# Extra Pool-engine work in the gather-issue loop of the second layer, with a small SBUF tensor to hold its result

A Trainium2 kernel in raw Bass, reviewed for correctness before it was run.

## The reference

~~~python
import numpy as np
import jax
import jax.numpy as jnp
def _softmax(x, axis=-1):
    return jax.nn.softmax(x, axis=axis)
def _gelu(x):
    return jax.nn.gelu(x, approximate=True)
def _silu(x):
    return jax.nn.silu(x)
def _sigmoid(x):
    return jax.nn.sigmoid(x)
def _layernorm(x, axis=-1, eps=1e-5):
    m = jnp.mean(x, axis=axis, keepdims=True)
    v = jnp.var(x, axis=axis, keepdims=True)
    return (x - m) / jnp.sqrt(v + eps)
def _scatter_add(tgt, idx, src, axis=0):
    return tgt.at[idx].add(src)
def _segment_sum(src, seg, n):
    return jax.ops.segment_sum(src, seg, n)
kernel_name = 'mk_conv_preact_d2_conv_nchw256_f6e5a5'
def setup_inputs(seed: int = 0):
    np.random.seed(seed)
    _w = jnp.asarray
    def _rec_inputs():
        import jax
        import jax.numpy as jnp
        _gk = jax.random.key(seed)
        x = -0.0006537 + 1.001 * jax.random.normal(jax.random.fold_in(_gk, 1), (1, 256, 96, 96), jnp.float32)
        return x
    x = _rec_inputs()
    def _L0_conv_setup():
        import jax, jax.numpy as jnp
        import numpy as np
        CUTOFF = 0.05
        def _freq_filter(x_chw, filter_type):
            x = jax.lax.stop_gradient(x_chw)
            C, H, W = x.shape
            a = jnp.abs(x)
            mn = a.min(axis=(1, 2), keepdims=True)
            ptp = a.max(axis=(1, 2), keepdims=True) - mn
            q = jnp.floor(255.0 * (a - mn) / ptp)
            f = jnp.fft.fftshift(jnp.fft.fft2(q), axes=(-2, -1))
            crow, ccol = (H // 2, W // 2)
            dr, dc = (int(CUTOFF * crow), int(CUTOFF * ccol))
            m = jnp.zeros((H, W), dtype=q.dtype)
            m = m.at[crow - dr:crow + dr, ccol - dc:ccol + dc].set(1.0)
            if filter_type == 'low_pass':
                m = 1.0 - m
            out = jnp.abs(jnp.fft.ifft2(jnp.fft.ifftshift(f * m, axes=(-2, -1))))
            return out.astype(x_chw.dtype)
        def _conv1x1(x, w, b):
            return jnp.einsum('oc,bchw->bohw', w, x) + b[None, :, None, None]
        key = jax.random.key(seed)
        ks = jax.random.split(key, 7)
        B, C, H, W = (1, 256, 96, 96)
        fuse = jax.random.normal(ks[0], (B, C, H, W), dtype=jnp.float32)
        s = 1.0 / np.sqrt(C)
        Wq = jax.random.normal(ks[1], (C, C), dtype=jnp.float32) * s
        bq = jax.random.normal(ks[2], (C,), dtype=jnp.float32) * 0.01
        Wk = jax.random.normal(ks[3], (C, C), dtype=jnp.float32) * s
        bk = jax.random.normal(ks[4], (C,), dtype=jnp.float32) * 0.01
        Wv = jax.random.normal(ks[5], (C, C), dtype=jnp.float32) * s
        bv = jax.random.normal(ks[6], (C,), dtype=jnp.float32) * 0.01
        return {'fuse': fuse, 'Wq': Wq, 'bq': bq, 'Wk': Wk, 'bk': bk, 'Wv': Wv, 'bv': bv}
    _L0_conv_all = _L0_conv_setup()
    _L0_conv_in = {k: v for k, v in _L0_conv_all.items() if k in ('Wq', 'bq', 'Wk', 'bk', 'Wv', 'bv', )}
    del _L0_conv_all
    def _L1_conv_setup():
        import jax, jax.numpy as jnp
        import numpy as np
        K = 4
        def grid_sample_bilinear_zeros(img, grid):
            b, c, H, W = img.shape
            h, w = (grid.shape[1], grid.shape[2])
            ix = (grid[..., 0] + 1.0) * (W * 0.5) - 0.5
            iy = (grid[..., 1] + 1.0) * (H * 0.5) - 0.5
            x0 = jnp.floor(ix)
            y0 = jnp.floor(iy)
            wx1 = ix - x0
            wx0 = 1.0 - wx1
            wy1 = iy - y0
            wy0 = 1.0 - wy1
            x0i = x0.astype(jnp.int32)
            y0i = y0.astype(jnp.int32)
            x1i = x0i + 1
            y1i = y0i + 1
            imgf = img.reshape(b, c, H * W)
            N = h * w
            def gather(xi, yi, wgt):
                valid = (xi >= 0) & (xi < W) & (yi >= 0) & (yi < H)
                xc = jnp.clip(xi, 0, W - 1)
                yc = jnp.clip(yi, 0, H - 1)
                idx = (yc * W + xc).reshape(b, 1, N)
                g = jnp.take_along_axis(imgf, jnp.broadcast_to(idx, (b, c, N)), axis=2)
                wv = (wgt * valid.astype(img.dtype)).reshape(b, 1, N)
                return g * wv
            out = gather(x0i, y0i, wx0 * wy0) + gather(x1i, y0i, wx1 * wy0) + gather(x0i, y1i, wx0 * wy1) + gather(x1i, y1i, wx1 * wy1)
            return out.reshape(b, c, h, w)
        key = jax.random.key(seed)
        ks = jax.random.split(key, 8)
        b, c, h, w = (8, 256, 96, 96)
        out_ch = 256
        x = jax.random.normal(ks[0], (b, c, h, w), dtype=jnp.float32)
        Wc = jax.random.normal(ks[1], (out_ch, c), dtype=jnp.float32) * 0.02
        bc = jax.random.normal(ks[2], (out_ch,), dtype=jnp.float32) * 0.02
        Woff = jax.random.normal(ks[3], (K, 2, c), dtype=jnp.float32) * 0.02
        boff = jax.random.normal(ks[4], (K, 2), dtype=jnp.float32) * 0.02
        Wwt = jax.random.normal(ks[5], (K, c), dtype=jnp.float32) * 0.02
        bwt = jax.random.normal(ks[6], (K,), dtype=jnp.float32) * 0.02
        return {'x': x, 'Wc': Wc, 'bc': bc, 'Woff': Woff, 'boff': boff, 'Wwt': Wwt, 'bwt': bwt}
    _L1_conv_all = _L1_conv_setup()
    _L1_conv_in = {k: v for k, v in _L1_conv_all.items() if k in ('Wc', 'bc', 'Woff', 'boff', 'Wwt', 'bwt', )}
    del _L1_conv_all
    return {
        "x": x,
        "L0_conv_Wq": _L0_conv_in["Wq"],
        "L0_conv_bq": _L0_conv_in["bq"],
        "L0_conv_Wk": _L0_conv_in["Wk"],
        "L0_conv_bk": _L0_conv_in["bk"],
        "L0_conv_Wv": _L0_conv_in["Wv"],
        "L0_conv_bv": _L0_conv_in["bv"],
        "L1_conv_Wc": _L1_conv_in["Wc"],
        "L1_conv_bc": _L1_conv_in["bc"],
        "L1_conv_Woff": _L1_conv_in["Woff"],
        "L1_conv_boff": _L1_conv_in["boff"],
        "L1_conv_Wwt": _L1_conv_in["Wwt"],
        "L1_conv_bwt": _L1_conv_in["bwt"],
    }
def reference(x, L0_conv_Wq, L0_conv_bq, L0_conv_Wk, L0_conv_bk, L0_conv_Wv, L0_conv_bv, L1_conv_Wc, L1_conv_bc, L1_conv_Woff, L1_conv_boff, L1_conv_Wwt, L1_conv_bwt):
    import jax
    import jax.numpy as jnp
    def _L0_conv_ref(fuse, Wq, bq, Wk, bk, Wv, bv):
        import jax, jax.numpy as jnp
        import numpy as np
        CUTOFF = 0.05
        def _freq_filter(x_chw, filter_type):
            x = jax.lax.stop_gradient(x_chw)
            C, H, W = x.shape
            a = jnp.abs(x)
            mn = a.min(axis=(1, 2), keepdims=True)
            ptp = a.max(axis=(1, 2), keepdims=True) - mn
            q = jnp.floor(255.0 * (a - mn) / ptp)
            f = jnp.fft.fftshift(jnp.fft.fft2(q), axes=(-2, -1))
            crow, ccol = (H // 2, W // 2)
            dr, dc = (int(CUTOFF * crow), int(CUTOFF * ccol))
            m = jnp.zeros((H, W), dtype=q.dtype)
            m = m.at[crow - dr:crow + dr, ccol - dc:ccol + dc].set(1.0)
            if filter_type == 'low_pass':
                m = 1.0 - m
            out = jnp.abs(jnp.fft.ifft2(jnp.fft.ifftshift(f * m, axes=(-2, -1))))
            return out.astype(x_chw.dtype)
        def _conv1x1(x, w, b):
            return jnp.einsum('oc,bchw->bohw', w, x) + b[None, :, None, None]
        B, C, H, W = fuse.shape
        scale = 1.0 / C ** 0.5
        FQ = jnp.broadcast_to(_freq_filter(fuse[0], 'high_pass'), fuse.shape)
        FK = jnp.broadcast_to(_freq_filter(fuse[0], 'low_pass'), fuse.shape)
        fuse_Query = _conv1x1(FQ, Wq, bq).reshape(B, C, H * W)
        fuse_Q_mask = fuse_Query.reshape(B * H, C * W)
        fuse_Query_t = jnp.transpose(fuse_Query, (0, 2, 1))
        fuse_Key = _conv1x1(FK, Wk, bk).reshape(B, C, H * W)
        Fuse_Q_mask = jnp.max(fuse_Q_mask, axis=0, keepdims=True)
        mask_KQ = jnp.einsum('bnc,bcm->bnm', fuse_Query_t, fuse_Key) * scale
        mask_KQ = jax.nn.softmax(mask_KQ, axis=0)
        mask_KQ = jnp.max(mask_KQ, axis=1)
        mask_KQ = mask_KQ.reshape(-1, W)
        mask_KQ = jnp.max(mask_KQ, axis=-1, keepdims=True)
        mask = (mask_KQ @ Fuse_Q_mask).reshape(B, C, H, W)
        fuse_Value = _conv1x1(fuse, Wv, bv)
        return fuse_Value + fuse_Value * mask
    def _L1_conv_ref(x, Wc, bc, Woff, boff, Wwt, bwt):
        import jax, jax.numpy as jnp
        import numpy as np
        K = 4
        def grid_sample_bilinear_zeros(img, grid):
            b, c, H, W = img.shape
            h, w = (grid.shape[1], grid.shape[2])
            ix = (grid[..., 0] + 1.0) * (W * 0.5) - 0.5
            iy = (grid[..., 1] + 1.0) * (H * 0.5) - 0.5
            x0 = jnp.floor(ix)
            y0 = jnp.floor(iy)
            wx1 = ix - x0
            wx0 = 1.0 - wx1
            wy1 = iy - y0
            wy0 = 1.0 - wy1
            x0i = x0.astype(jnp.int32)
            y0i = y0.astype(jnp.int32)
            x1i = x0i + 1
            y1i = y0i + 1
            imgf = img.reshape(b, c, H * W)
            N = h * w
            def gather(xi, yi, wgt):
                valid = (xi >= 0) & (xi < W) & (yi >= 0) & (yi < H)
                xc = jnp.clip(xi, 0, W - 1)
                yc = jnp.clip(yi, 0, H - 1)
                idx = (yc * W + xc).reshape(b, 1, N)
                g = jnp.take_along_axis(imgf, jnp.broadcast_to(idx, (b, c, N)), axis=2)
                wv = (wgt * valid.astype(img.dtype)).reshape(b, 1, N)
                return g * wv
            out = gather(x0i, y0i, wx0 * wy0) + gather(x1i, y0i, wx1 * wy0) + gather(x0i, y1i, wx0 * wy1) + gather(x1i, y1i, wx1 * wy1)
            return out.reshape(b, c, h, w)
        b, c, h, w = x.shape
        proj = jnp.einsum('bchw,oc->bohw', x, Wc) + bc[None, :, None, None]
        flows = jnp.einsum('bchw,koc->kbohw', x, Woff) + boff[:, None, :, None, None]
        flows = jnp.transpose(flows, (0, 1, 3, 4, 2))
        logits = jnp.einsum('bchw,kc->bkhw', x, Wwt) + bwt[None, :, None, None]
        weights = jax.nn.softmax(logits, axis=1)
        gy, gx = jnp.meshgrid(jnp.arange(h, dtype=x.dtype), jnp.arange(w, dtype=x.dtype), indexing='ij')
        base = jnp.stack((gx, gy), axis=-1)
        vgrid = base[None, None] + flows
        vx = 2.0 * vgrid[..., 0] / max(w - 1, 1) - 1.0
        vy = 2.0 * vgrid[..., 1] / max(h - 1, 1) - 1.0
        vgrid_scaled = jnp.stack((vx, vy), axis=-1)
        feats = jax.vmap(lambda g: grid_sample_bilinear_zeros(proj, g))(vgrid_scaled)
        out = jnp.einsum('kbohw,bkhw->bohw', feats, weights)
        return out
    def _gn(v, G=32, eps=1e-5):
        B_, C_, H_, W_ = v.shape
        g = v.reshape(B_, G, C_ // G, H_, W_)
        m = jnp.mean(g, axis=(2, 3, 4), keepdims=True)
        s = jnp.var(g, axis=(2, 3, 4), keepdims=True)
        return ((g - m) / jnp.sqrt(s + eps)).reshape(v.shape)
    def _ln_c(v, eps=1e-6):
        m = jnp.mean(v, axis=1, keepdims=True)
        s = jnp.var(v, axis=1, keepdims=True)
        return (v - m) / jnp.sqrt(s + eps)
    def _ln_t(v, eps=1e-5):
        m = jnp.mean(v, axis=-1, keepdims=True)
        s = jnp.var(v, axis=-1, keepdims=True)
        return (v - m) / jnp.sqrt(s + eps)
    def _to_tokens(v):
        B_, C_, H_, W_ = v.shape
        return v.reshape(B_, C_, H_ * W_).transpose(0, 2, 1)
    def _from_tokens(t, like):
        B_, C_, H_, W_ = like.shape
        return t.transpose(0, 2, 1).reshape(B_, C_, H_, W_)
    x = x + _L0_conv_ref(_gn(x), L0_conv_Wq, L0_conv_bq, L0_conv_Wk, L0_conv_bk, L0_conv_Wv, L0_conv_bv)
    x = x + _L1_conv_ref(_gn(x), L1_conv_Wc, L1_conv_bc, L1_conv_Woff, L1_conv_boff, L1_conv_Wwt, L1_conv_bwt)
    return x
_drawn_inputs = setup_inputs
def setup_inputs(seed=0):
    import zlib
    import numpy as np
    out = dict(_drawn_inputs(seed))
    spreads = {}
    factors = {'L0_conv_bq': 200.0,
     'L0_conv_bv': 5.404,
     'L1_conv_Wc': 37.951,
     'L1_conv_bc': 200.0,
     'L1_conv_Woff': 38.835,
     'L1_conv_boff': 64.0,
     'L1_conv_Wwt': 49.393,
     'L1_conv_bwt': 200.0}
    for name, (base, spread) in spreads.items():
        noise = np.random.default_rng([zlib.crc32(name.encode()), seed]).standard_normal(out[name].shape)
        drawn = base * np.exp(spread * noise) if base else spread * noise
        out[name] = jnp.asarray(drawn.astype(out[name].dtype))
    for name, factor in factors.items():
        out[name] = (out[name] * factor).astype(out[name].dtype)
    return out
~~~

## The kernel before

This version passed the check below.

Parts that the change does not touch are left out, as marked.

~~~python
import itertools
from contextlib import ExitStack
import numpy as np
import concourse.bass as bass
from concourse import mybir
F32 = mybir.dt.float32
BF16 = mybir.dt.bfloat16
F32R = mybir.dt.float32r
U32 = mybir.dt.uint32
ALU = mybir.AluOpType
ACT = mybir.ActivationFunctionType
AX_X = mybir.AxisListType.X
ds = bass.ds
P = 128
C, H, W = 256, 96, 96
HW = H * W
CB = C // P
NT = HW // P
GROUPS = 32
PER_GROUP = C // GROUPS
EPS = 1e-5
HEADS = 4
NFLOW = 3 * HEADS
NPROJ = C + NFLOW
LEVELS = 255.0
ROUND = 1.5 * 2.0 ** 23
CHUNK = 512
NCH = HW // CHUNK
QCH = 768
NQ = HW // QCH
QT = QCH // P
CUT = int(0.05 * (H // 2))
SPLITS = 3
ROWS = 32
STACK = SPLITS * ROWS
BLOCKS = 8
THIRD = HW // 3
THIRD_TILES = THIRD // P
# ... lines 39 to 96 left out
def build(nc, x, WqT, bq, WvT, bv, WpT, bp, out):
# ... lines 98 to 101 left out
    table = nc.dram_tensor("table", (HW + W, 2 * C), F32, kind="Internal").ap()
    with ExitStack() as ctx:
        def sb(name, shape, dt=F32):
            return ctx.enter_context(nc.sbuf_tensor(name, shape, dt))
        def sem(name):
            return ctx.enter_context(nc.semaphore(name))
        ps = ctx.enter_context(nc.psum_tensor("ps", [P, 8, CHUNK], F32))
# ... lines 109 to 138 left out
        with ExitStack() as c0:
            def sb0(name, shape, dt=F32):
                return c0.enter_context(nc.sbuf_tensor(name, shape, dt))
# ... lines 142 to 158 left out
            def synthesis(n):
                nc.gpsimd.dma_start(syn_ring[n % 2], k_["syn"][:, columns(n)]).then_inc(syn_landed[n % 2], 16)
            with ExitStack() as c1:
                def sb1(name, shape, dt=F32):
                    return c1.enter_context(nc.sbuf_tensor(name, shape, dt))
# ... lines 164 to 176 left out
                PIECES = [[3] * 6, [3] * 5 + [2, 1]]
# ... lines 178 to 207 left out
                PRE_CHUNKS = NQ
                AHEAD = 6
                EXTRA = 2
                PRE = CB * PRE_CHUNKS + EXTRA
                FOURS = NQ // 4
                assert NCH - PRE_CHUNKS == CB * FOURS
                with nc.Block(no_gpsimd_drain=True) as block:
# ... lines 215 to 239 left out
                    def _(dve):
                        V = nc.vector
# ... lines 242 to 336 left out
                        for u in range(2):
                            q_out(CB * NQ - 2 + u, u)
                    @block.gpsimd
                    def _(pool):
                        G = nc.gpsimd
# ... lines 342 to 362 left out
                        for t in range(CB):
                            pool.wait_ge(scale_ready, t + 1)
                            with pool.Fori(0, NQ // 2) as j:
                                for u in range(2):
# ... lines 367 to 369 left out
                                    pool.sem_inc(a_seen, 1)
                                    nc.gpsimd.tensor_scalar(t_ring[u][:, :], a_ring[u][:, :], column("less_mn")[:, t:t + 1],
                                                            column("sc")[:, t:t + 1], ALU.add, ALU.mult).then_inc(abs_free, 1)
                    @block.scalar
                    def _(act):
                        S = nc.scalar
# ... lines 376 to 421 left out
                    def _(pe):
                        T = nc.tensor
# ... lines 424 to 482 left out
                                pe.wait_ge(v_free, n)
                            h, kb = i // 2, i % 2
                            m = T.matmul(ps[:, 4, h * (CHUNK // 2):(h + 1) * (CHUNK // 2)], wvs[:, kb, 0:P],
                                         xs[:, kb, ds(chunk * CHUNK + h * (CHUNK // 2), CHUNK // 2)], start=kb == 0, stop=kb == 1)
                            if i == 3:
                                m.then_inc(v_psum, 1)
                        def four_steps(t, j, last=False):
                            for i in range(4):
                                u = i % 2
                                n = j * 4 + (t * NQ + i)
                                if not (last and i == 3):
                                    turn(n + 1, 1 - u)
                                v_quarter(j + (PRE + t * FOURS), j + (PRE_CHUNKS + t * FOURS), i)
                                pe.wait_ge(qt_ready, n + 1)
                                for k in range(QT):
                                    m = T.matmul(coef_psum(t), ana[:, ds(j * (4 * QT) + (i * QT + k), 1), :]
                                                 .rearrange("p a n -> p (a n)"),
                                                 qt_ring[u][:, k, :], start=False, stop=False, skip_group_check=True)
                                m.then_inc(qt_free, 1)
                        def coef_psum(t):
                            return ps[:, 6, t * P:(t + 1) * P]
                        def nothing(t, start):
                            T.matmul(coef_psum(t), mask[:, 0:P], mask[:, 0:P], start=start, stop=not start, skip_group_check=True)
                        pe.wait_ge(cst_ready, 5)
                        pe.wait_ge(bq_landed, 16 * 9)
                        turn(0, 0)
                        for t in range(CB):
                            nothing(t, True)
                            with pe.Fori(0, FOURS - (t == CB - 1)) as j:
                                four_steps(t, j)
                            if t == CB - 1:
                                four_steps(t, FOURS - 1, last=True)
                            nothing(t, False)
            with ExitStack() as c3:
                SLOTS = 3
                stage_all = sb0("stage", [P, SLOTS, 4 * C])
                stage = [[stage_all[:, i, h * 2 * C:(h + 1) * 2 * C].rearrange("p (a c) -> p a c", a=2) for h in range(2)]
                         for i in range(SLOTS)]
                stats = sb0("stats1", [P, CB, NCH, 6])
                ones_row = sb0("ones_row", [P, P])
                bias_row = sb0("bias_row", [P, NPROJ])
                grid = sb0("grid", [P, NT, NFLOW])
                zeros = sb0("zeros", [W, C])[:, :]
                ROUNDS = NCH // 3
                TPC = CHUNK // P
                LAG = 4
                def chunk_of(n):
                    return n % 3 * ROUNDS + n // 3
                with ExitStack() as c2:
                    def sb2(name, shape, dt=F32):
                        return c2.enter_context(nc.sbuf_tensor(name, shape, dt))
                    stack = sb2("stack", [STACK, 2, C], F32R)
                    sq_ring = [sb2(f"sq_ring{i}", [P, CHUNK]) for i in range(2)]
                    coef = sb2("coef", [STACK, C])
                    s2_ring = [[sb2(f"s2_ring{i}{c}", [P, CHUNK]) for c in range(CB)] for i in range(2)]
                    row_max = [sb2(f"row_max{i}", [P, 3, TPC, BLOCKS]) for i in range(2)]
                    bias_q = sb2("bias_q", [P, 2 * C])
                    m_f = sb2("m_f", [P, TPC, BLOCKS])
                    m_r = sb2("m_r", [P, TPC, BLOCKS])
                    m_p = sb2("m_p", [P, TPC, SPLITS, BLOCKS], BF16)
                coef_ready = sem("coef_ready")
                summed = sem("summed")
                stack_ready = sem("stack_ready")
                late_v_psum = sem("late_v_psum")
                late_v_out = sem("late_v_out")
                parts_ready = sem("parts_ready")
                sq_ready = sem("sq_ready")
                s2_ready = sem("s2_ready")
                root_ready = sem("root_ready")
                bias_psum = sem("bias_psum")
                bias_kept = sem("bias_kept")
                bias_filled = sem("bias_filled")
                second_filled = sem("second_filled")
                q_ready = sem("q_ready")
                max_done = sem("max_done")
                m_folded = sem("m_folded")
                m_ready = sem("m_ready")
                m_turned = sem("m_turned")
                mask_ready = sem("mask_ready")
                mask_psum = sem("mask_psum")
                y_ready = sem("y_ready")
                x1_ready = sem("x1_ready")
                stats1_done = sem("stats1_done")
                x1_turned = sem("x1_turned")
                stage_ready = sem("stage_ready")
                zeros_ready = sem("zeros_ready")
                stored = [sem(f"stored{i}") for i in range(SLOTS)]
                edges_stored = sem("edges_stored")
                EARLY_V = [(14, 5), (15, 7)]
                STEP_V = [(16, 6), (17, 7)]
                LATE_V = EARLY_V + STEP_V
                def late_v_of(n):
                    return max(0, chunk_of(n) - LATE_V[0][0] + 1)
                def no_mask_in(n):
                    return n % 3 > 0
                def spread_bank(n):
                    return 7 if n < NCH - LAG else n - (NCH - LAG)
                def sb3(name, shape, dt=F32):
                    return c3.enter_context(nc.sbuf_tensor(name, shape, dt))
                QUAD = 4 * C
                FLOWS = slice(C, C + 2 * HEADS)
                HEADS_COLS = slice(C, NPROJ)
                PAIRS = NT // 2
                LAST = PAIRS - 1
                BY_HEAD = ((3, 3, 2, 2), (3, 2, 2, 2), (3, 3, 3, 3), (3, 3, 3, 2))
                def kind(t):
                    return t % 2 + (2 if t >= NT - 2 else 0)
                ON_DVE = [[(k, q) for k in range(HEADS) for q in range(n[k])] for n in BY_HEAD]
                ON_PE = [[(k, q) for k in range(HEADS) for q in range(4) if (k, q) not in mine] for mine in ON_DVE]
                ND = [len(mine) for mine in ON_DVE]
                NP = [len(mine) for mine in ON_PE]
                HALF = 5
                TURNS = []
                for t in range(NT + 1):
                    rest = [(t - 1, n) for n in range(HALF, ND[kind(t - 1)])] if t > 0 else []
                    first = [(t, n) for n in range(HALF)] if t < NT else []
                    both = itertools.zip_longest(rest, first)
                    TURNS.append([a for two in both for a in two if a is not None])
                PLACE = {a: i for i, a in enumerate(itertools.chain(*TURNS))}
                SIZES = [1, 3, 8] + [12] * 5
                MOST = max(SIZES)
                FIRST = [sum(SIZES[:g]) for g in range(len(SIZES))]
                assert sum(SIZES) == NT
                GROUP_OF = [g for g, n in enumerate(SIZES) for _ in range(n)]
                UP_FRONT = 3
                FLOWS_AHEAD = 20
                weights = sb3("weights", [P, NT, HEADS, 4])
                wsum = sb3("wsum", [P, NT])
                index = sb3("index", [P, NT, HEADS], U32)
                wps = sb3("wps", [P, CB, NPROJ])
                mg_wide = sb3("mg_wide", [P, CB, P])
                first_x = late_first[:, :].rearrange("p (c n) -> p c n", c=CB)
                bias = sb3("bias", [P, C])
                pos = sb3("pos", [P, MOST, NFLOW])
                low = sb3("low", [P, MOST, 2 * HEADS])
                base = sb3("base", [P, MOST, 2 * HEADS])
                off = sb3("off", [P, MOST, 2 * HEADS])
                row = sb3("row", [P, MOST, HEADS])
                tent = sb3("tent", [P, 2, MOST, 2 * HEADS])
                top = sb3("top", [P, MOST])
                expo = sb3("expo", [P, MOST, HEADS])
                total = sb3("total", [P, MOST])
                share = sb3("share", [P, MOST])
                wy = sb3("wy", [P, 2, MOST, HEADS])
                FEWER = (slice(0, 119), slice(119, P))
                ON_FEWER = range(4, LAST, 5)
                DIAGS = 4
                assert max(NP) < 8
                v_flat = v[:, :, :].rearrange("p c n -> p (c n)")
                places = [v_flat[:, i * QUAD:(i + 1) * QUAD] for i in range(CB * HW // QUAD)]
                places += [stage_all[:, i, :] for i in range(2)]
                RING = 4
                assert len(places) == DIAGS + RING * HEADS
                def place_of(t, k):
                    return DIAGS + t % RING * HEADS + k
                def use_of(t):
                    return t // RING + 1
                ROLLED = (FIRST[5] - FLOWS_AHEAD) // 2
                NO_FLOWS = (NT - FLOWS_AHEAD) // 2
                assert (ROLLED - FIRST[4] // 2 + FLOWS_AHEAD // 2) % (MOST // 2) == 0 and ROLLED % 2 == 0 and NO_FLOWS % 2 == 0
                ahead = [sb3(f"ahead{i}", [P, CB, 2 * P])[:, :, :] for i in range(2)]
                ahead_ready = sem("ahead_ready")
                diag = [[a[:, n * P:(n + 1) * P] for n in range(max(NP))] for a in places[:DIAGS]]
                diag_sum = [a[:, 7 * P:8 * P] for a in places[:DIAGS]]
                sums = [wq[:, :, :], wvs[:, :, :]]
                sample = [pick_mask[:, :].rearrange("p (c n) -> p c n", c=CB), sb3("sample1", [P, CB, 2 * P])[:, :, :]]
                grid_landed = sem("grid_landed")
                mean1_in = sem("mean1_in")
                mean1_out = sem("mean1_out")
                var1_in = sem("var1_in")
                var1_out = sem("var1_out")
                first_ready = sem("first_ready")
                grid_ready = sem("grid_ready")
                std1_out = sem("std1_out")
                wide_ready = sem("wide_ready")
                wps_ready = sem("wps_ready")
                bias_row_ready = sem("bias_row_ready")
                bias_out = sem("bias_out")
                bias_ready = sem("bias_ready1")
                flow_psum = sem("flow_psum")
                flow_taken = sem("flow_taken")
                off_ready = sem("off_ready")
                index_ready = sem("index_ready")
                dist_ready = sem("dist_ready")
                tent_ready = sem("tent_ready")
                expo_in = sem("expo_in")
                expo_out = sem("expo_out")
                weights_ready = sem("weights_ready")
                landed = {i: sem(f"landed{i}") for i in range(DIAGS, len(places))}
                added = sem("added")
                diag_ready = sem("diag_ready")
                sum_ready = sem("sum_ready")
                used = sem("used")
                joined = sem("joined")
                turned = sem("turned")
                sample_ready = sem("sample_ready")
                projected = sem("projected")
                out_ready = sem("out_ready")
                written = sem("written")
                PE_SUM, DVE_SUM, TURNED, PROJECT = (0, 1), 2, (3, 4), (5, 6)
                LAST_TURNED, LAST_PROJECT = (TURNED[LAST % 2], PE_SUM[0]), (PROJECT[LAST % 2], 7)
                def flow_bank(g):
                    return (1, 4, 5)[g] if g < UP_FRONT else 7
                def added_by(t, n):
                    return PLACE[t, n] + 1
                def last_of_head(t, k):
                    return max(n for n, (head, _) in enumerate(ON_DVE[kind(t)]) if head == k)
                def diags_by(t):
                    return sum(NP[kind(i)] for i in range(t + 1))
                def used_by(t, k):
                    return t * HEADS + k + 1
                with nc.Block(no_gpsimd_drain=True) as block:
                    @block.sync
                    def _(sp):
                        sp.wait_ge(parts_ready, 2)
                        sp.dma_start(bias_row[:, :], bp.rearrange("(a n) -> a n", a=1).broadcast_to([P, NPROJ])).then_inc(grid_landed, 16)
                        sp.dma_start(grid[:, :, :], k_["grid"]).then_inc(grid_landed, 16)
                        sp.wait_ge(zeros_ready, 1)
                        sp.dma_start(table[0:W, 0:C], zeros).then_inc(edges_stored, 16)
                        sp.dma_start(table[HW:HW + W, C:2 * C], zeros).then_inc(edges_stored, 16)
                        def store(n):
                            u = n % SLOTS
                            for h in range(2):
                                sp.wait_ge(stage_ready, 2 * n + h + 1)
                                r = chunk_of(n) * CHUNK + h * 2 * P
                                sp.dma_start(table[r + W:r + W + 2 * P, 0:C].rearrange("(a p) c -> p a c", p=P),
                                             stage[u][h]).then_inc(stored[u], 16)
                                sp.dma_start(table[r:r + 2 * P, C:2 * C].rearrange("(a p) c -> p a c", p=P),
                                             stage[u][h]).then_inc(stored[u], 16)
                        for n in range(NCH):
                            store(n)
                        for p in range(LAST):
                            sp.wait_ge(out_ready, p + 1)
                            here = slice(p * 2 * P, (p + 1) * 2 * P)
                            for rows in FEWER if p in ON_FEWER else (slice(0, P),):
                                sp.dma_start(out_c[rows, :, here], xs[rows, :, here]).then_inc(written, 16)
                        for i in range(2):
                            sp.wait_ge(out_ready, LAST + 1 + i)
                            here = slice((NT - 2 + i) * P, (NT - 1 + i) * P)
                            sp.dma_start(out_c[:, :, here], xs[:, :, here]).then_inc(written, 16)
                        sp.wait_ge(written, 16 * (PAIRS + 1 + len(ON_FEWER) * (len(FEWER) - 1)))
                    @block.gpsimd
                    def _(pool):
                        nc.gpsimd.memset(zeros, 0.0).then_inc(zeros_ready, 1)
                        def biased_grid():
                            pool.wait_ge(grid_landed, 32)
                            nc.gpsimd.tensor_scalar(bias_row[:, FLOWS], bias_row[:, FLOWS], W / (W - 1.0), 0.0, ALU.mult, ALU.add) \
                                .then_inc(bias_row_ready, 1)
                            pool.wait_ge(bias_row_ready, 1)
                            nc.gpsimd.tensor_tensor(grid[:, :, :], grid[:, :, :],
                                                    bias_row[:, None, HEADS_COLS].broadcast_to([P, NT, NFLOW]), ALU.add) \
                                .then_inc(grid_ready, 1)
                        for n in range(NCH + LAG):
                            if n + 2 < NCH:
                                pool.wait_ge(parts_ready, 2 * n + 2)
                                synthesis(n + 2)
                            if n == 2:
                                biased_grid()
                            if n < LAG:
                                continue
                            pool.wait_ge(y_ready, n - LAG + 1)
                            here = columns(n - LAG)
                            for cb in range(CB):
                                nc.gpsimd.tensor_tensor(xs[:, cb, here], xs[:, cb, here], v[:, cb, here], ALU.add) \
                                    .then_inc(x1_ready, 1)
                        for u in range(len(stored)):
                            pool.wait_ge(stored[u], 64 * (NCH // len(stored)))
                        pool.wait_ge(edges_stored, 32)
                        for t in range(NT):
                            if t in FIRST:
                                pool.wait_ge(index_ready, GROUP_OF[t] + 1)
                            for k in range(HEADS):
                                a = place_of(t, k)
                                if t >= RING:
                                    pool.wait_ge(added, added_by(t - RING, last_of_head(t - RING, k)))
                                    pool.wait_ge(used, used_by(t - RING, k))
                                nc.gpsimd.indirect_dma_start(places[a], None, table,
                                                             bass.IndirectOffsetOnAxis(ap=index[:, t, k:k + 1], axis=0)) \
                                    .then_inc(landed[a], 16)
                    @block.vector
                    def _(dve):
                        V = nc.vector
                        V.tensor_copy(coef[:, :], ps[0:STACK, 6, 0:CB * P]).then_inc(coef_ready, 1)
                        dve.wait_ge(summed, 1)
                        both = ps[0:STACK, 4, :].rearrange("p (a n) -> p a n", a=2)
                        link(dve, V.tensor_copy(stack[:, :, :], both))
                        r = slice(2 * ROWS, STACK)
                        V.tensor_tensor(stack[r, :, :], both[r, :, :], stack[r, :, :].bitcast(F32), ALU.subtract) \
                            .then_inc(stack_ready, 1)
                        def square_sums(n):
                            for cb in range(CB):
                                dve.wait_ge(sq_ready, 2 * n + cb + 1)
                                if n >= 2:
                                    dve.wait_ge(q_ready, 2 * (n - 2) + 2)
                                V.tensor_tensor(s2_ring[n % 2][cb][:, :], sq_ring[cb][:, :], ps[:, 2 * cb + 1, :],
                                                ALU.add).then_inc(s2_ready, 1)
                        def maxima(n, h):
                            dve.wait_ge(q_ready, 2 * n + h + 1)
                            if n >= 6:
                                dve.wait_ge(m_folded, 4 * (n // 3 - 1))
                            V.tensor_reduce(row_max[n // 3 % 2][:, n % 3, 2 * h:2 * h + 2, :],
                                            ps[:, 4 + h, :].rearrange("p (t g r) -> p t r g", t=2, r=BLOCKS), AX_X, ALU.max) \
                                .then_inc(max_done, 1)
                        def fold(r):
                            dve.wait_ge(max_done, 6 * (r + 1))
                            if r > 0:
                                dve.wait_ge(m_turned, r)
                            part = [row_max[r % 2][:, t, :, :] for t in range(3)]
                            for t in range(1, 3):
                                so_far = part[0] if t == 1 else m_f[:, :, :]
                                cut = 3 * t % BLOCKS
                                V.tensor_tensor(m_f[:, :, cut:BLOCKS], so_far[:, :, cut:BLOCKS], part[t][:, :, 0:BLOCKS - cut],
                                                ALU.max).then_inc(m_folded, 1)
                                V.tensor_tensor(m_f[:, :, 0:cut], so_far[:, :, 0:cut], part[t][:, :, BLOCKS - cut:BLOCKS],
                                                ALU.max).then_inc(m_folded, 1)
                                dve.wait_ge(m_folded, 4 * r + 2 * t)
                            link(dve, V.tensor_copy(m_p[:, :, 0, :], m_f[:, :, :]))
                            link(dve, V.tensor_tensor(m_r[:, :, :], m_f[:, :, :], m_p[:, :, 0, :], ALU.subtract))
                            link(dve, V.tensor_copy(m_p[:, :, 1, :], m_r[:, :, :]))
                            link(dve, V.tensor_tensor(m_f[:, :, :], m_r[:, :, :], m_p[:, :, 1, :], ALU.subtract))
                            V.tensor_copy(m_p[:, :, 2, :], m_f[:, :, :]).then_inc(m_ready, 1)
                        def product(n):
                            dve.wait_ge(mask_psum, n + 1)
                            if late_v_of(n):
                                dve.wait_ge(late_v_out, late_v_of(n))
                            both = ps[:, spread_bank(n), None, :].broadcast_to([P, CB, CHUNK])
                            V.scalar_tensor_tensor(v[:, :, columns(n)], both, 1.0, v[:, :, columns(n)],
                                                   ALU.add, ALU.mult).then_inc(y_ready, 1)
                        def stat(n):
                            for cb in range(CB):
                                dve.wait_ge(x1_ready, 2 * n + cb + 1)
                                V.bn_stats(stats[:, cb, n, :], xs[:, cb, columns(n)]).then_inc(stats1_done, 1)
                        square_sums(0)
                        for n in range(NCH):
                            if n >= 1:
                                maxima(n - 1, 1)
                            if n >= 3 and n % 3 == 0:
                                fold(n // 3 - 1)
                            if n >= LAG:
                                product(n - LAG)
                            if n + 1 < NCH:
                                square_sums(n + 1)
                            maxima(n, 0)
                            if n >= LAG + 1:
                                stat(n - LAG - 1)
                        maxima(NCH - 1, 1)
                        fold(ROUNDS - 1)
                        for n in range(NCH - LAG, NCH):
                            product(n)
                            stat(n - 1)
                        for t in range(CB):
                            dve.wait_ge(x1_ready, 2 * (NCH - 1) + t + 1)
                            V.bn_stats(stats[:, t, NCH - 1, :], xs[:, t, columns(NCH - 1)]).then_inc(stats1_done, 1)
                            dve.wait_ge(stats1_done, 2 * (NCH - 1) + t + 1)
                            V.bn_aggr(column("mv")[:, 2 * t:2 * t + 2], stats[:, t, :, :].rearrange("p a b -> p (a b)")) \
                                .then_inc(mean1_in, 1)
                        V.memset(ones_row[:, :], 1.0).then_inc(wide_ready, 1)
                        dve.wait_ge(mean1_in, CB)
                        dve.wait_ge(mean1_out, 1)
                        mv = column("mv").rearrange("p (t k) -> p k t", k=2)
                        link(dve, V.tensor_tensor(column("d"), mv[:, 0, :], ps[:, 0, 0:2], ALU.subtract))
                        link(dve, V.tensor_tensor(column("mean"), column("d"), column("d"), ALU.mult))
                        V.tensor_tensor(column("e"), column("mean"), mv[:, 1, :], ALU.add).then_inc(var1_in, 1)
                        link(dve, V.tensor_scalar(column("mg"), ps[:, 0, 0:2], -1.0, None, ALU.mult))
                        for t in range(CB):
                            V.tensor_scalar(first_x[:, t, :], xs[:, t, 0:P], column("mg")[:, t:t + 1], None,
                                            ALU.add).then_inc(first_ready, 1)
                        dve.wait_ge(std1_out, 1)
                        link(dve, V.reciprocal(column("rstd1"), column("std")))
                        V.tensor_tensor(wps[:, :, HEADS_COLS], wp[:, :, HEADS_COLS],
                                        column("rstd1")[:, :, None].broadcast_to([P, CB, NFLOW]), ALU.mult).then_inc(wps_ready, 1)
                        dve.wait_ge(wide_ready, 1)
                        for t in range(CB):
                            V.tensor_scalar(mg_wide[:, t, :], ones_row[:, :], column("mg")[:, t:t + 1], None,
                                            ALU.mult).then_inc(wide_ready, 1)
                        dve.wait_ge(grid_ready, 1)
                        def pairs_of(a, i):
                            return a.rearrange("p t (k c) -> p t k c", c=2)[:, :, :, i]
                        def locate(g):
                            n, t0 = SIZES[g], FIRST[g]
                            r = slice(0, n)
                            dve.wait_ge(flow_psum, t0 + n)
                            both = ps[:, flow_bank(g), 0:n * NFLOW].rearrange("p (t f) -> p t f", f=NFLOW)
                            V.tensor_tensor(pos[:, r, :], both, grid[:, t0:t0 + n, :], ALU.add).then_inc(flow_taken, 1)
                            dve.wait_ge(flow_taken, g + 1)
                            at = pos[:, r, 0:2 * HEADS]
                            below = mark(V.tensor_scalar(low[:, r, :], at, -0.5, 0.0, ALU.add, ALU.max))
                            dve.wait_ge(link_sem, below)
                            link(dve, V.tensor_scalar(base[:, r, :], low[:, r, :], W - 2.0, ROUND, ALU.min, ALU.add))
                            link(dve, V.tensor_scalar(low[:, r, :], base[:, r, :], 1.0, -ROUND, ALU.mult, ALU.add))
                            link(dve, V.scalar_tensor_tensor(row[:, r, :], pairs_of(low[:, r, :], 1), float(W),
                                                             pairs_of(low[:, r, :], 0), ALU.mult, ALU.add))
                            V.tensor_scalar(index[:, t0:t0 + n, :], row[:, r, :], float(W), None, ALU.add).then_inc(index_ready, 1)
                            V.tensor_tensor(off[:, r, :], low[:, r, :], at, ALU.subtract).then_inc(off_ready, 1)
                        def soften(g):
                            n = SIZES[g]
                            r = slice(0, n)
                            logit = pos[:, r, 2 * HEADS:NFLOW]
                            link(dve, V.tensor_reduce(top[:, r], logit, AX_X, ALU.max))
                            V.tensor_tensor(expo[:, r, :], logit, top[:, r, None].broadcast_to([P, n, HEADS]), ALU.subtract) \
                                .then_inc(expo_in, 1)
                        def weigh(g):
                            n, t0 = SIZES[g], FIRST[g]
                            r = slice(0, n)
                            dve.wait_ge(expo_out, g + 1)
                            link(dve, V.tensor_reduce(total[:, r], expo[:, r, :], AX_X, ALU.add))
                            link(dve, V.reciprocal(share[:, r], total[:, r]))
                            link(dve, V.tensor_tensor(expo[:, r, :], expo[:, r, :], share[:, r, None].broadcast_to([P, n, HEADS]),
                                                      ALU.mult))
                            dve.wait_ge(tent_ready, g + 1)
                            for i in range(2):
                                ins = V.tensor_tensor(wy[:, i, r, :], pairs_of(tent[:, i, r, :], 1), expo[:, r, :], ALU.mult)
                            link(dve, ins)
                            for i in range(2):
                                for j in range(2):
                                    ins = V.tensor_tensor(weights[:, t0:t0 + n, :, 2 * i + j], pairs_of(tent[:, i, r, :], 0),
                                                          wy[:, j, r, :], ALU.mult)
                            link(dve, ins)
                            V.tensor_reduce(wsum[:, t0:t0 + n], weights[:, t0:t0 + n, :, :].rearrange("p t k q -> p t (k q)"),
                                            AX_X, ALU.add).then_inc(weights_ready, 1)
# ... lines 903 to 986 left out
                    def _(act):
                        S = nc.scalar
# ... lines 989 to 1112 left out
                    def _(pe):
                        T = nc.tensor
# ... lines 1115 to 1254 left out
                        NP_PAIR = NP[0] + NP[1]
# ... lines 1256 to 1365 left out
def kernel(**inputs):
# ... lines 1367 to 1379 left out
    for name, a in laid.items():
        a = np.ascontiguousarray(a)
        arrays[f"in_{name}_dram"] = a
        args.append(nc.dram_tensor(f"in_{name}_dram", a.shape, _mybir.dt.from_np(a.dtype), kind="ExternalInput").ap())
    args.append(nc.dram_tensor("out_0_dram", (1, C, H, W), _mybir.dt.from_np(np.dtype("float32")),
# ... lines 1385 to 1389 left out
~~~

## The change

The Pool queue issues one indirect gather per pixel tile and head, 288 in all, running ahead as far as the ring of four tiles allows. The change puts a tiny Pool instruction after each gather so that the gathers are issued at a steadier pace. The instruction writes zero to a one-column scratch tensor that nothing reads, so the data path and all semaphore counts should stay as they were.

~~~diff
--- before.py
+++ after.py
@@ -619,8 +619,9 @@
                 off = sb3("off", [P, MOST, 2 * HEADS])
                 row = sb3("row", [P, MOST, HEADS])
                 tent = sb3("tent", [P, 2, MOST, 2 * HEADS])
                 top = sb3("top", [P, MOST])
+                pause = sb3("pause", [P, 1])
                 expo = sb3("expo", [P, MOST, HEADS])
                 total = sb3("total", [P, MOST])
                 share = sb3("share", [P, MOST])
                 wy = sb3("wy", [P, 2, MOST, HEADS])
@@ -758,8 +759,9 @@
                                     pool.wait_ge(used, used_by(t - RING, k))
                                 nc.gpsimd.indirect_dma_start(places[a], None, table,
                                                              bass.IndirectOffsetOnAxis(ap=index[:, t, k:k + 1], axis=0)) \
                                     .then_inc(landed[a], 16)
+                                nc.gpsimd.memset(pause[:, :], 0.0)
                     @block.vector
                     def _(dve):
                         V = nc.vector
                         V.tensor_copy(coef[:, :], ps[0:STACK, 6, 0:CB * P]).then_inc(coef_ready, 1)
~~~

## The check

The check is the build for the chip, then a run in the instruction-level simulator with its race detector on. The run must end, and the outputs must be finite and agree with the reference within bounds. The ways it can end:

A. it passes
B. a data race: two accesses to the same memory (SBUF, PSUM or DRAM) that nothing orders, a PSUM bank conflict among them
C. a semaphore race: a wait that different increments can meet, or an increment or clear that is not ordered with a wait and can change what the wait sees
D. deadlock or hang: instructions wait on each other for ever, whether the build finds the cycle, the simulator stops, or the run times out
E. NaN or inf turns up in an output or on the way
F. wrong values: finite, but they differ from the reference by more than the check allows
G. a read of memory that was never written or still holds another tile's data, or an access out of bounds
H. the build refuses the kernel: no space, an operand or instruction that the hardware rules do not allow, or a check of the builder such as low-precision accumulation
I. the chip stops the program with an error

## The review, before the run

The change adds one allocation, `pause = sb3("pause", [P, 1])`, and one unsignalled instruction per gather, `nc.gpsimd.memset(pause[:, :], 0.0)`. Risks follow in order.

**The scratch tensor against itself.** `NT * HEADS` = 72 * 4 = 288 memsets write the same column with no semaphore between them. Writer and writer are both Pool, and no instruction reads `pause`. The Trainium skill's page "GPSIMD Engine Reference" warns about a Pool instruction that reads partitions another core wrote. Here each core rewrites only its own 16 partitions, in queue order, with the same value. The kernel's own `link` calls guard same-engine read-after-write, which does not occur here. Elsewhere one wait on the last of several instructions stands for all of them: `link(dve, ins)` after the `wy` loop covers both writes. That fits in-order completion on an engine. Whether the detector also demands a wait between two same-engine writes is not settled by any visible line, and this place deserves the least trust.

**The scratch tensor against older tensors.** The `c2` stack closes before the `sb3` calls, so `c3` tensors can reuse `c2` addresses. Assume a bump allocator starting at the same base.
- `weights` to `tent` take about 12,928 bytes per partition, so `pause` lands near byte 12,976 after `top`.
- `s2_ring[1][0]` covers about 11,264 to 13,312, so the two overlap.
- The first memset follows `pool.wait_ge(index_ready, GROUP_OF[t] + 1)` at t = 0.
- DVE raises `index_ready` in `locate`, after all of `square_sums`, `maxima`, `fold`, `product` and `stat`.
- `maxima` waits on `q_ready` for every chunk, which also closes the readers of `s2_ring`.

The overlap is therefore ordered.

**The shift of later tensors.** `expo`, `total`, `share`, `wy`, `ahead` and `sample1` move by 4 to 32 bytes. `ahead` lies over `s2_ring[1][1]`, `row_max` and `bias_q`, and the shift can change which bytes meet. In the visible code, `expo`, `total`, `share` and `wy` are filled only after the flow projections, which need the statistics. The writers of `ahead` and `sample1` are not shown, but they serve the same later phase. The statistics come after `mean1_in`, which depends on the last `x1_ready`, hence on the last `y_ready`, `mask_psum` and final `fold`. The `c2` phase is finished by then, so moving the boundary opens no new window. The gather targets, in `v` and `stage_all`, are allocated earlier and do not move.

**Semaphores.** The memset has no `then_inc` and no wait. `landed[a]` still gains 16 per gather, and `added`, `used` and `index_ready` keep their counts. For t >= 4 Pool still waits on `added_by(t - RING, ...)` and `used_by(t - RING, k)` before refilling a place. No increment moves ahead of a wait.

**Deadlock.** The memset depends on nothing. The skill's page "SBUF — State Buffer" says a DVE 2-port instruction can block GpSimd for its duration. That is a bounded stall, not a cycle.

**End of the block.** `no_gpsimd_drain=True` may leave the last memset in flight when the block ends. Nothing shown reuses that column afterwards, and output completion is held by `sp.wait_ge(written, ...)`.

**Operand rules.** The destination is SBUF, F32, 128 partitions and one element, the same form as the existing `nc.gpsimd.memset(zeros, 0.0)`. Shifted F32 operands stay on 4-byte boundaries.

**Space.** `xs` and `v` take 147,456 bytes per partition. The visible second-phase tensors take about 39,000 more. The constants are not all shown, so the margin is unknown, but the addition is at most a few tens of bytes.

**Values and NaN.** No arithmetic operand changes and `pause` is never read. No uninitialised read is added.

Chances: A 68%, B 24%, C 1%, D 1%, E 0.5%, F 1%, G 1%, H 3%, I 0.5%.

Forecast: A.

## The result

The version failed with a data race.

~~~text
RaceCondition: Single-core race (core 0)
WRITE(pause) without proper synchronization with prior op WRITE(pause) which is Pool instruction #100, but this WRITE is only synchronized with Pool instructions through #98.
Prior Instruction I-1719 :  PL Memset out=[dt.float32@pause_set:[[1, 128], [1, 1]]] mode=Const constant=0 
Current Instruction I-1723 :  PL Memset out=[dt.float32@pause_set:[[1, 128], [1, 1]]] mode=Const constant=0 
~~~

## The repair

A later version passed the same check. Against the failing version:

~~~diff
--- before.py
+++ after.py
@@ -614,19 +614,19 @@
                 first_x = late_first[:, :].rearrange("p (c n) -> p c n", c=CB)
                 bias = sb3("bias", [P, C])
                 pos = sb3("pos", [P, MOST, NFLOW])
                 low = sb3("low", [P, MOST, 2 * HEADS])
                 base = sb3("base", [P, MOST, 2 * HEADS])
                 off = sb3("off", [P, MOST, 2 * HEADS])
                 row = sb3("row", [P, MOST, HEADS])
                 tent = sb3("tent", [P, 2, MOST, 2 * HEADS])
                 top = sb3("top", [P, MOST])
-                pause = sb3("pause", [P, 1])
+                pause = sb3("pause", [P, NT, HEADS])
                 expo = sb3("expo", [P, MOST, HEADS])
                 total = sb3("total", [P, MOST])
                 share = sb3("share", [P, MOST])
                 wy = sb3("wy", [P, 2, MOST, HEADS])
                 FEWER = (slice(0, 119), slice(119, P))
                 ON_FEWER = range(4, LAST, 5)
                 DIAGS = 4
                 assert max(NP) < 8
                 v_flat = v[:, :, :].rearrange("p c n -> p (c n)")
@@ -754,19 +754,19 @@
                                 pool.wait_ge(index_ready, GROUP_OF[t] + 1)
                             for k in range(HEADS):
                                 a = place_of(t, k)
                                 if t >= RING:
                                     pool.wait_ge(added, added_by(t - RING, last_of_head(t - RING, k)))
                                     pool.wait_ge(used, used_by(t - RING, k))
                                 nc.gpsimd.indirect_dma_start(places[a], None, table,
                                                              bass.IndirectOffsetOnAxis(ap=index[:, t, k:k + 1], axis=0)) \
                                     .then_inc(landed[a], 16)
-                                nc.gpsimd.memset(pause[:, :], 0.0)
+                                nc.gpsimd.memset(pause[:, t, k:k + 1], 0.0)
                     @block.vector
                     def _(dve):
                         V = nc.vector
                         V.tensor_copy(coef[:, :], ps[0:STACK, 6, 0:CB * P]).then_inc(coef_ready, 1)
                         dve.wait_ge(summed, 1)
                         both = ps[0:STACK, 4, :].rearrange("p (a n) -> p a n", a=2)
                         link(dve, V.tensor_copy(stack[:, :, :], both))
                         r = slice(2 * ROWS, STACK)
                         V.tensor_tensor(stack[r, :, :], both[r, :, :], stack[r, :, :].bitcast(F32), ALU.subtract) \
~~~

## Which parts matter

Each of these was run through the same check:

- only the part of the repair at lines 623 to 623 (from `pause = sb3("pause", [P, 1])`) of the failing version: failed with a data race, as before
- only the part of the repair at lines 763 to 763 (from `nc.gpsimd.memset(pause[:, :], 0.0)`) of the failing version: was refused by the build ("IndexError: too many indices for AP: access pattern is 2-dimensional, but 3 were indexed /   line 1388, in kernel: build(nc, *args) /   line 725, in build: @block.gpsimd")

## Why

The fault is a same-engine write-after-write that no semaphore orders. `pause = sb3("pause", [P, 1])` allocates one column, and `nc.gpsimd.memset(pause[:, :], 0.0)` writes that whole column after every gather. The loop runs `NT` = 72 tiles times `HEADS` = 4, so 288 Pool instructions write the same bytes.

None of them carries a `then_inc`. No semaphore ever records that a memset has finished, so no wait can cover one directly.

The waits already in the loop do not help indirectly. For t < `RING` = 4, only `pool.wait_ge(index_ready, GROUP_OF[t] + 1)` appears, at the tiles in `FIRST`. That count comes from DVE's `locate`, which in the code shown depends on no memset of `pause`.

From t = 4 on, `added` and `used` concern the gather of tile t - 4. Between the memset of trip 4t + k and that of trip 4t + k + 1, the waits for head k + 1 speak of the gather at trip 4t + k + 1 - 16. That gather was issued 15 trips before the memset in question. So in the code shown no wait orders a consecutive pair of these memsets.

The message says this. Both instructions are `PL Memset` with `pause_set:[[1, 128], [1, 1]]`. The later one "is only synchronized with Pool instructions through #98", while the earlier one is #100. Program order on Pool does not count as synchronization for this check.

The repair changes the two lines together. `pause = sb3("pause", [P, NT, HEADS])` gives 288 cells per partition, and `nc.gpsimd.memset(pause[:, t, k:k + 1], 0.0)` writes each cell exactly once. No two memsets share a byte, so there is nothing left to order. That removes the race itself. It adds no wait, and the memsets remain unordered among themselves. The cost is 72 * 4 * 4 = 1,152 bytes per partition in place of 4, and the passing run shows that this fits.

The part runs show that neither line is enough. With only the declaration changed, `pause[:, :]` still names the whole tensor in every trip, and the run failed with a data race as before. With only the memset changed, the tensor is still 2-dimensional and the build stopped with "too many indices for AP: access pattern is 2-dimensional, but 3 were indexed". The other lines printed in the repair are unchanged context.

Another cure would keep the single column, attach a `then_inc` on a new semaphore to each memset itself, and make Pool wait on it before the next one (not run).

The evidence points to the first pair of trips. The pair at t = 0, k = 0 and k = 1 is already unordered.

## On a chip

This pair would do no harm to the results on a chip: every memset writes the same zero, and nothing reads `pause`, which the change itself introduced. That rests on the code. The Trainium skill's page "GPSIMD Engine Reference" does say that consecutive Pool instructions are no barrier between the Q7 cores, but its warning is about reading partitions that a different core wrote. Here each core rewrites only its own 16 partitions, so that warning does not by itself cover this pair.

## The review in hindsight

The review found the right place. It stated that 288 memsets write one column "with no semaphore between them", called it the least trusted place and gave B 24%, but chose A.

The step that went wrong was "That fits in-order completion on an engine." It leaned on `link(dve, ins)` after the `wy` loop. Those two writes go to `wy[:, 0]` and `wy[:, 1]`, which are disjoint. The example shows that one later signal can stand for an earlier instruction. It does not show that overlapping writes need no signal.

The review also said the `link` calls guard same-engine read-after-write, and that no visible line settles whether two same-engine writes need a wait. The visible `maxima` shows more than read-after-write. DVE waits with `dve.wait_ge(m_folded, 4 * (n // 3 - 1))` before it overwrites `row_max`, and `m_folded` is raised by DVE's own `fold`. A same-engine write-after-read is therefore guarded by a semaphore as well.

The equal value and the missing reader were arguments about harm, while the check asks about order. The review's address-shift, semaphore-count and space points were consistent with the passing repair, which declares the tensor at the same line.

## What to carry to other kernels

When an instruction is added to a loop in hand-synchronized code, ask what its destination overlaps on the next trip, even if nothing reads it and the value never changes. This race detector does not accept program order on Pool as ordering two writes to the same bytes. Give each trip its own bytes, as the passing repair does, and change the allocation and the index together. An instruction without an increment cannot itself be waited on, and waits about a ring slot several tiles back say nothing of the instruction just issued.
